# A change to a kernel

A Trainium2 kernel in raw Bass. Each change is traced through the code before it is run; then its result is given, and at the end why.

## The inputs

From the reference program:

~~~python
kernel_name = 'mk_seq_postln_d1_jaxref_r8_6560d0'
~~~

The reference program's inputs, by name, type and shape:

~~~text
L0_attn_x: float32 [8, 1024, 128]
L0_attn_in_proj_w: float32 [128, 772]
L0_attn_conv_w: float32 [4, 512]
L0_attn_conv_b: float32 [512]
L0_attn_norm_w: float32 [256]
L0_attn_out_proj_w: float32 [256, 128]
L0_attn_dt_bias: float32 [4]
L0_attn_A_log: float32 [4]
L0_attn_D: float32 [4]
L0_ffn_router_w: float32 [128, 14]
L0_ffn_rms_w: float32 [14, 128]
L0_ffn_w1: float32 [14, 128, 256]
L0_ffn_w2: float32 [14, 256, 128]
L0_ffn_rms_w_s: float32 [2, 128]
L0_ffn_w1_s: float32 [2, 128, 256]
L0_ffn_w2_s: float32 [2, 256, 128]
~~~

## The kernel

This version passes the check below. Parts that the changes do not touch are left out, as marked.

~~~python
from contextlib import ExitStack
import concourse.bass as bass
from concourse import mybir
F32 = mybir.dt.float32
F32R = mybir.dt.float32r
BF16 = mybir.dt.bfloat16
I32 = mybir.dt.int32
U32 = mybir.dt.uint32
ET = mybir.EngineType
ALU = mybir.AluOpType
ACT = mybir.ActivationFunctionType
AX = mybir.AxisListType
P = 128
BANK = 512
TAPS = 4
TOP_K = 2
LN_EPS = 1e-5
RMS_EPS = 1.1920929e-07
# ... lines 19 to 33 stand in the diff
)
class Once:
    def __init__(self, engine, semaphores):
        self.engine, self.semaphores, self.had = engine, semaphores, {}
    def wait_ge(self, name, value):
        if value > self.had.get(name, 0):
            self.had[name] = value
            self.engine.wait_ge(self.semaphores[name], value)
class BankOrder:
    def __init__(self, banks, uses):
        self.banks, self.uses = banks, uses
        self.place = {use: n for n, use in enumerate(uses)}
    def bank(self, *use):
        return self.banks[self.place[use] % len(self.banks)]
    def before(self, *use):
        n = self.place[use] - len(self.banks)
        return self.uses[n] if n >= 0 else None
def mamba_moe(nc, xT_d, x_d, w_in_d, conv_w_d, conv_b_d, norm_w_d, w_out_d, dt_bias_d, a_log_d,
              d_skip_d, router_d, rms_w_d, w1_d, w2_d, out_d):
    D = xT_d.shape[0]
    TOK = xT_d.shape[1]
    NB = 8
    NC = TOK // P
    CPB = NC // NB
    NT = NC // 4
    TPB = NT // NB
    NH = dt_bias_d.shape[1]
    DI = norm_w_d.shape[1] * P
    HD = DI // NH
    NBLK = conv_b_d.shape[1]
    NE = w1_d.shape[1] // (2 * P)
    NR = router_d.shape[1]
    HB = 2
    NSH = (NE - NR) * HB
    W = 4 * P
    DT_COL = w_in_d.shape[1] - P
# ... lines 70 to 73 left out
    ROW = D + 1
    FIRST, LAST = -AHEAD, NC + 32
# ... lines 76 to 84 left out
    def at(i, lo, n):
        return 0 <= i - lo < n
    def due(i, n):
        t = (i - n) // 4
        return t if (i - n) % 4 == 0 and 0 <= t < NT else None
    def steps_range(c):
        return 0 if c < STEPS[0][1] else 1 if c < STEPS[1][1] else 2
    def kept_upto(c):
        return c + 1 - (c // CPB + 1)
# ... lines 94 to 102 stand in the diff
    act_uses += [("dt", q) for q in range(DTQ[1])]
    for i in range(FIRST, LAST):
        if i == -2:
            act_uses += [("turn", n) for n in turns_of(0)]
            act_uses += [("sums", n) for n in range(3)]
        if i == 1:
            act_uses += [("turn", n) for n in turns_of(1)]
            act_uses += [("sums", 3 + n) for n in range(3)]
        if i == 9:
            act_uses += [("turn", n) for n in turns_of(2)]
            act_uses += [("sums", 6 + n) for n in range(3)]
        if at(i, 1, NC):
# ... lines 115 to 122 stand in the diff
        if due(i, 16) is not None:
            act_uses.append(("xnT", due(i, 16)))
        if due(i, 17) is not None:
            dve_uses.append(("router", due(i, 17)))
        if due(i, 19) is not None:
# ... lines 128 to 144 left out
    with ExitStack() as ctx:
        def sb(name, shape, dt=F32):
            return ctx.enter_context(nc.sbuf_tensor(name, shape, dt))
        xT = sb("xT", [P, TOK])
        x = sb("x", [P, NC, D])
        w_in = sb("w_in", [P, w_in_d.shape[1]])
        conv_w = sb("conv_w", [P, NBLK, TAPS])
        conv_b = sb("conv_b", [P, NBLK])
# ... lines 153 to 161 left out
        ident = sb("ident", [P, P])
# ... lines 163 to 174 left out
        step_decay = sb("step_decay", [P, NC, NH])
        decay_turned = sb("decay_turned", [P, len(TURNS), P])
        into = sb("into", [P, NC, NH])
        outof = sb("outof", [P, NC, NH])
        whole = sb("whole", [P, NC, NH])
# ... lines 180 to 191 stand in the diff
        xdt = [sb(f"xdt{i}", [P, DI + HD]) for i in range(2)]
        xend = [sb(f"xend{i}", [P, DI]) for i in range(2)]
        xskip = sb("xskip", [P, DI])
        state = [sb(f"state{i}", [P, DI]) for i in range(2)]
        state_kept = sb("state_kept", [P, DI])
# ... lines 197 to 202 left out
        g_rs = sb("g_rs", [P, NC])
        gT = [sb(f"gT{i}", [P, DI // P, P]) for i in range(2)]
        bn = sb("bn", [P, NC, 6])
        mv = sb("mv", [P, NC, 2])
        rstd = sb("rstd", [P, NC])
# ... lines 208 to 210 left out
        x_rs = sb("x_rs", [P, NC])
# ... lines 212 to 226 left out
        gsum = sb("gsum", [P, NC])
        gden = sb("gden", [P, NC])
        pick_v = sb("pick_v", [P, NC, TOP_K])
# ... lines 230 to 245 stand in the diff
        w1_now = [carve(HB * P) for _ in range(8)]
        gexp = carve(NC * NR).rearrange("p (c r) -> p c r", c=NC)
        AREA_UNITS = 4 * -(-used[0] // W)
        hidden_r = [hid[i][:] for i in range(4)]
        carve, _ = carver(xT[:])
# ... lines 251 to 256 left out
        carve, _ = carver(mix[0][:].rearrange("p h i -> p (h i)"))
# ... lines 258 to 262 left out
        carve, _ = carver(mix[1][:].rearrange("p h i -> p (h i)"))
# ... lines 264 to 271 left out
        dma_semaphores = (
            [f"{n}_loaded" for n, _, _ in small_params] + [f"xT{b}_loaded" for b in range(NB)]
            + [f"x{b}_loaded" for b in range(NB)] + ["w_in_loaded", "w1_loaded", "w2_loaded", "w1r_loaded", "w2r_loaded",
               "filler_region", "filled", "dispatched0", "dispatched1", "stored", "decay_rows"]
            + [f"decay{b}_loaded" for b in range(len(decay_all))]
            + [f"slots_in{b}" for b in range(len(slots_in))] + [f"returned{b}" for b in range(len(slots_out))]
# ... lines 278 to 284 stand in the diff
        w1_v = w1_d.rearrange("p (e f) -> p e f", e=NE)
        w2_v = w2_d.rearrange("p (e k f) -> p e k f", e=NE, k=HB)
        def released(use):
# ... lines 288 to 294 stand in the diff
                "gram": ("state", n - 1) if n >= 2 else ("mix", n + 1),
            }[kind]
        def regs_of(engine, table, n, width, hi):
            _, vals = nc.values_load_multi_w_load_instructions(
# ... lines 299 to 311 stand in the diff
            e.dma_start(w_in[:], w_in_d).then_inc(S["w_in_loaded"], 16)
            e.dma_start(xT[:, 0:span], xT_d[:, 0:span]).then_inc(S["xT0_loaded"], 16)
            for b in range(NB):
                if b:
                    e.dma_start(xT[:, b * span:(b + 1) * span], xT_d[:, b * span:(b + 1) * span]).then_inc(S[f"xT{b}_loaded"], 16)
                e.dma_start(x[:, b * CPB:(b + 1) * CPB, :], x_d[:, b * CPB:(b + 1) * CPB, :]).then_inc(S[f"x{b}_loaded"], 16)
# ... lines 318 to 320 left out
            on.wait_ge("consts", N_CONSTS)
            e.dma_start(dispatched[NR * REGION:NR * REGION + P, :], filler[:]).then_inc(S["filler_region"], 16)
            def rows_out(n):
                c0, c1 = TURNS[n]
                on.wait_ge("rows_copied", n + 1)
                e.dma_start(decay_rows[c0 * NH:c1 * NH, :], decay_turned[0:(c1 - c0) * NH, n, :]).then_inc(S["decay_rows"], 16)
            for c in range(NC):
# ... lines 328 to 330 left out
                b = c % len(decay_all)
                on.wait_ge("decay_rows", 16 * (1 + max(n for n in range(len(TURNS)) if TURNS[n][0] <= c)))
                on.wait_ge("running", c + 1 - len(decay_all))
# ... lines 334 to 340 stand in the diff
            on.wait_ge("table", 1)
            ends = regs_of(ET.SP, fill_row, 0, NR, NR * REGION)
            for n in range(NR):
                e.dma_start(dispatched[bass.ds(ends[n], P), :], filler[:]).then_inc(S["filled"], 16)
            on.wait_ge("dispatched1", (NT // 2) * 8 * 16)
            on.wait_ge("dispatched0", (NT // 2) * 8 * 16)
# ... lines 347 to 349 left out
            for gr in range(GROUPS):
                b = gr % len(slots_in)
                if gr >= len(slots_in):
                    on.wait_ge("slotsT", gr - len(slots_in) + 1)
                    on.wait_ge(f"returned{(gr - len(slots_in)) % len(slots_out)}", ((gr - len(slots_in)) // len(slots_out) + 1) * 64)
                if gr % 2 == 0:
                    first_rows = regs_of(ET.SP, row_reg, 4 * gr, 8, NR * REGION)
                for n in range(4):
                    e.dma_start(slots_in[b][:, n, :], dispatched[bass.ds(first_rows[4 * (gr % 2) + n], P), :]).then_inc(S[f"slots_in{b}"], 16)
# ... lines 359 to 377 left out
        def pool_program(e):
            on = Once(e, S)
            def const(made):
                made.then_inc(S["consts"])
# ... lines 382 to 388 left out
            on.wait_ge("consts", 1)
# ... lines 390 to 392 left out
            const(e.affine_select(out=ident[:], in_=ones[:], compare_op=ALU.is_equal, fill=0.0, base=0, pattern=[[1, P]], channel_multiplier=-1))
            const(e.memset(filler[:, 0:D], 0.0))
            const(e.iota(filler[:, D:ROW].bitcast(I32), pattern=[[0, 1]], base=NOWHERE, channel_multiplier=0))
            const(e.iota(expert_no_i[:], pattern=[[1, NR]], base=0, channel_multiplier=0))
            const(e.iota(tile_no_i[:], pattern=[[1, 8]], base=0, channel_multiplier=8))
# ... lines 398 to 404 stand in the diff
                base = dst if keep is None else keep
                e.tensor_scalar(base, src, mul, add, ALU.mult, ALU.add).then_inc(S[signal])
# ... lines 407 to 423 stand in the diff
                    power(g_rs[:, 4 * t:4 * t + 4], g_ss[:, 4 * t:4 * t + 4], 1.0 / DI, LN_EPS, "g_rs", t)
                t = due(i, 10)
                if t is not None:
# ... lines 427 to 429 left out
                if t is not None:
                    on.wait_ge("x_squares", 4 * t + 4)
                    power(x_rs[:, 4 * t:4 * t + 4], x_ss[:, 4 * t:4 * t + 4], 1.0 / D, RMS_EPS, "x_rs", t, keep=x_ms[:, 4 * t:4 * t + 4])
                t = due(i, 15)
                if t is not None:
# ... lines 435 to 437 left out
                    e.iota(rows[t % 3][:, :, :, D:ROW].bitcast(I32).rearrange("p k c o -> p k (c o)"), pattern=[[TOK, TOP_K], [P, 4]],
                           base=4 * t * P, channel_multiplier=1).then_inc(S["row_targets"])
                c = i - 2
                if at(i, 2, NC) and c % CPB:
# ... lines 442 to 453 stand in the diff
                        per = 4 if t == NT - 1 else 2
                        for m in range(n * per, min((n + 1) * per, 8)):
                            k, c4 = divmod(m, 4)
                            on.wait_ge("rows_taken", 6 * t + 6)
                            on.wait_ge("xn", 5 * t + 5)
                            on.wait_ge("row_targets", t + 1)
# ... lines 460 to 462 left out
                if at(i, 2, NC):
                    on.wait_ge("d_skip_loaded", 16)
                    on.wait_ge("xb", c + 1)
                    on.wait_ge("y_inside", c)
                    e.tensor_tensor(heads(xskip[:]), heads(xb[c % len(xb)][:, 0:DI]), per_head(d_skip[:]), ALU.mult).then_inc(S["xskip"])
            for gr in range(GROUPS):
                b, sb_ = gr % len(slots_out), gr % len(slots_in)
                on.wait_ge("routed_out", gr + 1)
                on.wait_ge(f"slots_in{sb_}", 64 * (gr // len(slots_in) + 1))
# ... lines 472 to 480 left out
        def tensor_program(e):
            on = Once(e, S)
            def act_bank(*use):
                if (was := act_ring.before(*use)) is not None:
                    on.wait_ge(*released(was))
                return act_ring.bank(*use)
# ... lines 487 to 492 left out
            def dt_raws(group):
                c0, c1 = STEPS[group]
                for q in range(c0 // 4, c1 // 4):
                    on.wait_ge("w_in_loaded", 16)
                    on.wait_ge(f"xT{4 * q // CPB}_loaded", 16)
                    bank = act_bank("dt", q)
                    for c in range(4 * q, 4 * q + 4):
                        mm = e.matmul(bank[:, c % 4 * P:(c % 4 + 1) * P], xT[:, c * P:(c + 1) * P], w_in[:, DT_COL:], start=True, stop=True)
                    mm.then_inc(S["dt_raw"])
            def chunk_sums(group):
                c0, c1 = STEPS[group]
                on.wait_ge("dt_step", DT_CHAIN * (group + 1))
                on.wait_ge("consts", N_CONSTS)
                for n in turns_of(group):
                    t0, t1 = TURNS[n]
                    on.wait_ge("step_decay", group + 1)
                    bank = act_bank("turn", n)
                    e.transpose(bank[0:(t1 - t0) * NH, 0:P], step_decay[:, t0:t1, :].rearrange("p c h -> p (c h)"), ident[:]).then_inc(S["rows_turned"])
                for n, lhs in enumerate((upto, beyond, ones)):
# ... lines 512 to 517 stand in the diff
                    chunk_sums(0)
                if i == 1:
                    chunk_sums(1)
                if i == 9:
                    chunk_sums(2)
                c = i - 1
                if at(i, 1, NC):
                    on.wait_ge(f"xT{c // CPB}_loaded", 16)
                    bank = act_bank("z", c)
# ... lines 527 to 545 stand in the diff
                    bank = act_bank("gT", c)
                    for k in range(DI // P):
                        tr = e.transpose(bank[:, k * P:(k + 1) * P], g[c % len(g)][:, k * P:(k + 1) * P], ident[:])
                    tr.then_inc(S["gT"])
                for u in shared_units(i):
                    if u >= 4:
                        t, c4 = divmod(u - 4, 4)
                        on.wait_ge("hidden_silu", 4 * t + 4)
                        on.wait_ge("w2_loaded", 16)
                        on.wait_ge("shared_added", t)
                        for n in range(NSH):
                            e_no, k = divmod(n, HB)
                            mm = e.matmul(down_bank[:, c4 * P:(c4 + 1) * P], hid[(4 * t + n) % NHID][:, c4 * P:(c4 + 1) * P], w2_shared[:, e_no, k, :],
                                          start=(n == 0), stop=(n == NSH - 1))
                        mm.then_inc(S["down"])
# ... lines 561 to 568 left out
                if at(i, 5, NC):
# ... lines 570 to 572 left out
                    for k in range(DI // P):
                        mm = e.matmul(proj_bank[:, c % 4 * D:(c % 4 + 1) * D], gT[c % 2][:, k, :], w_out[:, k, :], start=(k == 0), stop=(k == DI // P - 1))
                    mm.then_inc(S["out_proj"])
                t = due(i, 16)
                if t is not None:
                    on.wait_ge("xn", 5 * t + 4)
                    bank = act_bank("xnT", t)
                    for k in range(4):
                        tr = e.transpose(bank[:, k * P:(k + 1) * P], rows[t % 3][:, 0, k, 0:D], ident[:])
                    tr.then_inc(S["xnT"])
                t = due(i, 17)
                if t is not None:
# ... lines 585 to 587 left out
                    for k in range(4):
                        mm = e.matmul(bank[:, k * P:(k + 1) * P], xnT[t][:, k * P:(k + 1) * P], router[:], start=True, stop=True)
                    mm.then_inc(S["router_out"])
                t = due(i, 19)
                if t is not None:
# ... lines 593 to 596 left out
                    for c in range(4):
                        mm = e.matmul(bank[:, (c + 1) * NR:n5].rearrange("p (n r) -> p n r", r=NR), ones_b[:],
                                      ch[:, c:c + 1, :].to_broadcast([P, 4 - c, NR]), start=False, stop=(c == 3), skip_group_check=True)
                    mm.then_inc(S["rank"])
                if i == -3:
                    dt_raws(1)
                if i == 3:
                    dt_raws(2)
                if at(i, 0, NC + 2):
# ... lines 606 to 621 stand in the diff
                    for k in range(NH):
# ... lines 623 to 630 stand in the diff
                bank = dve_bank("slotsT", gr)
                for n in range(4):
                    tr = e.transpose(bank[:, n * P:(n + 1) * P], slots_in[b][:, n, 0:D], ident[:])
                tr.then_inc(S["slotsT"])
            def routed_hidden(n2):
                bank = act_bank("routed", n2)
                for n in (2 * n2, 2 * n2 + 1):
# ... lines 638 to 640 left out
                    for k in range(HB):
                        off = (n % 2 * HB + k) * P
                        mm = e.matmul(bank[:, off:off + P], w1_now[b][:, k * P:(k + 1) * P], slotsT[gr % len(slotsT)][:, n % 4 * P:(n % 4 + 1) * P], start=True, stop=True)
                mm.then_inc(S["routed_hidden"])
# ... lines 645 to 649 left out
            for gr in range(GROUPS):
# ... lines 651 to 659 left out
                for n in range(4 * gr, 4 * gr + 4):
                    n2, j = n // 2, n % 4
                    on.wait_ge("routed_silu", n2 + 1)
                    for k in range(HB):
                        off = (n % 2 * HB + k) * P
                        mm = e.matmul(bank[:, j * P:(j + 1) * P], hidden_r[n2 % len(hidden_r)][:, off:off + P],
# ... lines 666 to 669 left out
        def scalar_program(e):
# ... lines 671 to 675 left out
            def dt_exp(group):
# ... lines 677 to 679 left out
            def chunk_decays(group):
# ... lines 681 to 696 left out
            for i in range(FIRST, LAST):
# ... lines 698 to 704 left out
                if at(i, 1, NC):
                    on.wait_ge("z", c + 1)
                    on.wait_ge("gated", c + 1 - len(zs))
                    e.activation(zs[c % len(zs)][:], act_ring.bank("z", c)[:, 0:DI], ACT.Silu).then_inc(S["z_silu"])
                c = i
                if at(i, 0, NC):
                    on.wait_ge("token_major", c + 1)
                    was = c - len(xb)
                    if was >= 0:
                        on.wait_ge("state_add", was + 1)
# ... lines 715 to 737 stand in the diff
                    on.wait_ge("g_squares", c)
                    e.activation(squares_g[:], g[c % len(g)][:], ACT.Square, accum_out=g_ss[:, c:c + 1]).then_inc(S["g_squares"])
                    on.wait_ge("gT", c + 1)
                    on.wait_ge("out_proj", c - 1)
                    e.activation(gT[c % 2][:].rearrange("p k i -> p (k i)"), act_ring.bank("gT", c)[:, 0:DI], ACT.Copy).then_inc(S["gT_copied"])
                for u in shared_units(i):
                    if u < NC:
                        on.wait_ge("hidden", u + 1)
# ... lines 746 to 749 left out
                        e.activation(hid[u % NHID][:], act_ring.bank("hidden", u)[:], ACT.Silu).then_inc(S["hidden_silu"])
                t = due(i, 12)
                if t is not None:
                    on.wait_ge("shift", t + 1)
                    normalise(t, "x1")
                    for c in range(4 * t, 4 * t + 4):
                        on.wait_ge("x1", c + 1)
                        on.wait_ge("x_squares", c)
                        e.activation(squares_x[:], x[:, c, :], ACT.Square, accum_out=x_ss[:, c:c + 1]).then_inc(S["x_squares"])
                t = due(i, 15)
                if t is not None:
                    buf = rows[t % 3]
                    on.wait_ge("x_rs", 2 * t + 2)
# ... lines 763 to 765 left out
                    for c in range(4 * t, 4 * t + 4):
                        e.activation(buf[:, 0, c % 4, 0:D], x[:, c, :], ACT.Copy, scale=x_rs[:, c:c + 1]).then_inc(S["xn"])
                    on.wait_ge("xn", 5 * t + 4)
                    e.activation(buf[:, 1, :, 0:D], buf[:, 0, :, 0:D], ACT.Copy).then_inc(S["xn"])
                t = due(i, 16)
                if t is not None:
# ... lines 772 to 777 stand in the diff
                    dt_exp(2)
            on.wait_ge("gate", 2)
            e.activation(gexp[:], gexp[:], ACT.Exp).then_inc(S["gate_exp"])
            e.activation(pick_v[:], pick_v[:], ACT.Exp).then_inc(S["gate_exp"])
            on.wait_ge("down", NC)
            for n2 in range(2 * GROUPS):
# ... lines 784 to 787 left out
                e.activation(hidden_r[n2 % len(hidden_r)], act_ring.bank("routed", n2)[:], ACT.Silu).then_inc(S["routed_silu"])
# ... lines 789 to 800 left out
        def vector_program(e):
# ... lines 802 to 811 left out
            def steps_of(group):
                c0, c1 = STEPS[group]
                cut = slice(c0, c1)
                bias = dt_bias[:].unsqueeze(1).to_broadcast([P, 4, NH])
# ... lines 816 to 853 left out
                e.scalar_tensor_tensor(t, p, 2.0, v, ALU.mult, ALU.add).then_inc(S["dt_step"])
# ... lines 855 to 857 left out
                e.tensor_tensor(al, t, rates, ALU.mult).then_inc(S["dt_step"])
# ... lines 859 to 862 left out
            def ln_stats(t, n):
# ... lines 864 to 866 left out
                for j, c in enumerate(range(4 * t, 4 * t + 4)):
                    on.wait_ge("ln_stats", 8 * n + j + 1)
                    e.bn_aggr(mv[:, c, :], bn[:, c, :]).then_inc(S["ln_stats"])
                    yield
# ... lines 871 to 884 stand in the diff
                on.wait_ge(f"decay{b}_loaded", 16 * (c // len(decay_all) + 1))
                on.wait_ge("mix", c - 1)
                e.tensor_tensor_scan(flat(running[c % 2]), flat(decay_all[b]), flat(ident_heads[:]), 0.0, ALU.mult, ALU.add).then_inc(S["running"])
                yield
                on.wait_ge("gram", c + 1)
                on.wait_ge("running", c + 1)
                on.wait_ge("y_out", c - 1)
                e.tensor_tensor(mix[c % 2][:], running[c % 2], dve_ring.bank("gram", c)[:, DI:DI + P].unsqueeze(1).to_broadcast([P, NH, P]), ALU.mult).then_inc(S["mix"])
                yield
            def scale_x(c):
                h = c % 2
                on.wait_ge("xb", c + 1)
                on.wait_ge("dt_step", DT_CHAIN * (steps_range(c) + 1))
                on.wait_ge("y_out", c - 1)
                on.wait_ge("xend", c - 1)
                e.tensor_tensor(heads(xdt[h][:, 0:DI]), heads(xb[c % len(xb)][:, 0:DI]), per_head(dt[:, c, :]), ALU.mult).then_inc(S["xdt"])
# ... lines 901 to 912 left out
                    e.tensor_copy(state[c % 2][:], bank[:, 0:DI]).then_inc(S["state"])
                else:
                    on.wait_ge("state_kept", kept_upto(c))
                    e.tensor_tensor(state[c % 2][:], bank[:, 0:DI], state_kept[:], ALU.add).then_inc(S["state"])
# ... lines 917 to 938 left out
            def choose(t):
                c0, cut = 4 * t, slice(4 * t, 4 * t + 4)
                bank = dve_ring.bank("router", t)
                on.wait_ge("router_out", t + 1)
                on.wait_ge("x_rq", t + 1)
                e.tensor_tensor(logits[:, cut, :], bank[:].rearrange("p (c r) -> p c r", c=4)[:, :, 0:NR], x_rq[:, cut].unsqueeze(2).to_broadcast([P, 4, NR]), ALU.mult).then_inc(S["logits"])
                yield
                on.wait_ge("logits", t + 1)
                for c in range(4):
                    e.max(top_v[:, c0 + c, :], logits[:, c0 + c, :]).then_inc(S["top"])
                    yield
                for c in range(4):
                    on.wait_ge("top", 9 * t + c + 1)
                    e.max_index(top_i[:, c, :], top_v[:, c0 + c, :], logits[:, c0 + c, :]).then_inc(S["top"])
                    yield
                on.wait_ge("top", 9 * t + 8)
                on.wait_ge("hot", 3 * t)
                e.tensor_copy(top_f[:], top_i[:, :, 0:TOP_K]).then_inc(S["top"])
                yield
                on.wait_ge("top", 9 * t + 9)
                on.wait_ge("rows_taken", 6 * t)
                for k in range(TOP_K):
                    e.tensor_tensor(hot[:, k], expert_no[:].unsqueeze(1).to_broadcast([P, 4, NR]), top_f[:, :, k:k + 1].to_broadcast([P, 4, NR]), ALU.is_equal).then_inc(S["hot"])
                    yield
                on.wait_ge("hot", 3 * t + 2)
                on.wait_ge("rank", t - 1)
                e.tensor_tensor(chosen[t % 2][:, 0:4, :], hot[:, 0], hot[:, 1], ALU.add).then_inc(S["hot"])
                yield
            def rows_to_take(t):
                bank, n5 = dve_ring.bank("rank", t), 5 * NR
                now, then = next_row[t % 2], next_row[(t + 1) % 2]
                on.wait_ge("rank", t + 1)
                on.wait_ge("consts_cast", 2)
                on.wait_ge("rows_taken", 6 * t)
                e.tensor_tensor(row_of[:], bank[:, 0:4 * NR].rearrange("p (c r) -> p c r", r=NR), now[:].unsqueeze(1).to_broadcast([P, 4, NR]), ALU.add).then_inc(S["rows_taken"])
                yield
                e.tensor_tensor(then[:], bank[:, 4 * NR:n5], now[:], ALU.add).then_inc(S["rows_taken"])
                yield
                on.wait_ge("rows_taken", 6 * t + 1)
                for k in range(TOP_K):
                    e.tensor_tensor(row_hot[:, k], hot[:, k], row_of[:], ALU.mult).then_inc(S["rows_taken"])
                    yield
                on.wait_ge("rows_taken", 6 * t + 4)
                e.tensor_reduce(row_f[:], row_hot[:].rearrange("p k c r -> p (k c) r"), AX.X, ALU.add).then_inc(S["rows_taken"])
                yield
                on.wait_ge("rows_taken", 6 * t + 5)
                if t >= 2:
                    on.wait_ge(f"dispatched{t % 2}", (t // 2) * 128)
                e.tensor_copy(row_u[t % 2][:], row_f[:]).then_inc(S["rows_taken"])
                yield
# ... lines 989 to 1032 left out
            def in_turn(chains, later):
                while chains:
                    chains = [g for g in chains if next(g, g) is not g]
                    next(later, None)
            def run(chain):
                for _ in chain:
                    pass
# ... lines 1040 to 1049 stand in the diff
                    on.wait_ge("w1_loaded", 16)
                    on.wait_ge("rms_w_loaded", 16)
                    for n in range(NE - NR):
                        e.tensor_scalar(w1_shared[:, n], w1_shared[:, n], rms_w[:, NR + n:NR + n + 1], None, ALU.mult).then_inc(S["w1_scaled"])
                t = due(i, 15)
                if t is not None:
                    on.wait_ge("x_rs", 2 * t + 2)
                    e.tensor_tensor(x_rq[:, 4 * t:4 * t + 4], x_ms[:, 4 * t:4 * t + 4], x_rs[:, 4 * t:4 * t + 4], ALU.mult).then_inc(S["x_rq"])
# ... lines 1058 to 1065 stand in the diff
                if at(i, 3, NC):
                    chains.append(gate_y(i - 3))
                if due(i, 18) is not None:
                    chains.append(choose(due(i, 18)))
# ... lines 1070 to 1075 stand in the diff
                if t is not None:
                    on.wait_ge("out_proj", 4 * t + 4)
                    on.wait_ge("g_rs", 2 * t + 2)
                    on.wait_ge(f"x{4 * t // CPB}_loaded", 16)
                    for n in range(4):
                        c = 4 * t + n
                        e.scalar_tensor_tensor(x[:, c, :], proj_bank[:, n * D:(n + 1) * D], g_rs[:, c:c + 1], x[:, c, :], ALU.mult, ALU.add).then_inc(S["residual"])
# ... lines 1083 to 1087 left out
                for u in shared_units(i):
                    if u >= 4 and u % 4 == 3:
# ... lines 1090 to 1092 left out
                        e.tensor_tensor(x[:, 4 * t:4 * t + 4, :], down_bank[:].rearrange("p (c d) -> p c d", c=4), x[:, 4 * t:4 * t + 4, :], ALU.add).then_inc(S["shared_added"])
# ... lines 1094 to 1199 left out
~~~

## The check

Each version is built for the chip and then run in the instruction-level simulator with its race detector on. The run must end, and the outputs must be finite and agree with the reference within bounds. A version can fail by a data race, a semaphore race, a deadlock, NaN or inf, wrong values, a read of memory that it has not written, or a refusal by the build. The simulator fills memory that was never written with NaN and refuses most reads of bytes that still belong to an earlier tile. The race detector takes semaphore waits and drains, with what follows from them, as order. Queue order serves between TensorE's matmuls and transposes, except in the row-tile case below; on another engine it does not order a compute instruction's write after an earlier compute instruction's read, whatever the distance. It also counts as data races, when nothing orders them, two engines on one PSUM bank and 32-partition quadrant, reads included; two matmuls from different row tiles of one tiling mode into one bank and quadrant; and two Pool instructions in which different Q7 cores both read or both write the same 16 partitions, the cores being counted from each operand's start partition. A wait on an engine's compute instruction covers its earlier compute instructions. Most reads of SBUF or PSUM bytes last written under another tensor's name are refused, padding included.

## Change 1, to the kernel above

~~~diff
--- before.py
+++ after.py
@@ -19,15 +19,15 @@
 GATE_EPS = 1e-9
 A_FLOOR = -200.0
 LOG1P_TERMS = 8
-AHEAD = 5
+AHEAD = 6
 LAG = 32
 COMPUTE_SEMAPHORES = (
-    "consts", "halo", "tail", "state_kept", "xskip", "g_rs", "rstd", "x_rs", "row_targets",
+    "consts", "state_kept", "xskip", "g_rs", "rstd", "x_rs", "row_targets",
     "consts_cast", "w_out_scaled", "rate_negated", "dt_raw_added", "dt_step", "conv", "running", "state",
     "xdt", "xend", "mix", "y_carried", "y_inside", "y_sum", "gated", "residual", "ln_stats", "shift", "x_rq",
     "logits", "top", "hot", "rows_taken", "shared_added", "w1_scaled", "table", "slots_turned", "w1_picked",
     "routed_out", "gate", "routed_added",
-    "rate", "dt_exp", "chunk_decays", "step_decay", "rows_copied", "xbc_raw", "xbc_silu", "z_silu", "g_squares", "x_squares", "xb",
+    "rate", "dt_exp", "chunk_decays", "step_decay", "rows_copied", "conv_first", "xbc_silu", "z_silu", "g_squares", "x_squares", "xb",
     "gT_copied", "x1", "x2", "xn", "xnT_copied", "hidden_silu", "routed_silu", "gate_exp", "second_scaled",
     "dt_raw", "chunk_sums", "rows_turned", "xbc", "z", "token_major", "gram", "state_add", "y_out", "gT",
     "out_proj", "xnT", "router_out", "rank", "hidden", "down", "slotsT", "routed_hidden", "routed_down",
@@ -94,9 +94,29 @@
     def shared_units(i):
         past = lambda i: max(0, i - LAG) if i < DRAIN else DRAIN - LAG + 2 * (i - DRAIN)
         return [u for u in range(past(i), past(i + 1)) if u < NC + 4]
-    def conv_unit(i, ahead):
-        u = i + ahead
-        return u if 0 <= u < NT * NBLK else None
+    SEQ = CPB * P
+    conv_units, conv_at = [], []
+    for half in range(2):
+        for k in range(NBLK):
+            conv_units.append((0, k, half * W, W))
+            conv_at.append(FIRST + half * NBLK + k)
+    for b in range(1, NB):
+        for k in range(NBLK):
+            conv_units.append((b, k, 0, SEQ))
+            conv_at.append(2 + k if b == 1 else b * CPB - 9 + 2 * k)
+    unit_at = {i: u for u, i in enumerate(conv_at)}
+    late_tap = [u >= 2 * NBLK and i + 1 not in unit_at for u, i in enumerate(conv_at)]
+    def conv_unit(i, ago):
+        return unit_at.get(i - ago)
+    def conv_done(i):
+        for ago in (1, 2):
+            u = conv_unit(i, ago)
+            if u is not None and late_tap[u] == (ago == 2):
+                return u
+        return None
+    def units_upto(c, k):
+        b = c // CPB
+        return (b + 1) * NBLK + k + 1 if b else (NBLK if c % CPB >= W // P else 0) + k + 1
     def turns_of(group):
         return [n for n, (c0, c1) in enumerate(TURNS) if STEPS[group][0] <= c0 < STEPS[group][1]]
     act_uses, dve_uses = [], []
@@ -115,8 +135,6 @@
             act_uses.append(("z", i - 1))
         if at(i, 0, NC):
             act_uses.append(("xb", i))
-        if conv_unit(i, AHEAD) is not None:
-            act_uses.append(("xbc", conv_unit(i, AHEAD)))
         if at(i, 4, NC):
             act_uses.append(("gT", i - 4))
         act_uses += [("hidden", u) for u in shared_units(i) if u < NC]
@@ -180,12 +198,9 @@
         decay_area = sb("decay_area", [P, 7, NH, P])
         decay_all = [decay_area[:, i] for i in range(5)]
         running = [decay_area[:, 5 + i] for i in range(2)]
-        w1_routed = decay_area[:].rearrange("p n h i -> p (n h i)")[:, 0:NR * HB * P].rearrange("p (e f) -> p e f", e=NR)
-        raw = [sb(f"raw{i}", [P, TAPS - 1 + W]) for i in range(3)]
-        tail = sb("tail", [P, NBLK, TAPS - 1])
-        xbcT_area = sb("xbcT_area", [P, 2, NBLK, W])
+        xbcT_area = sb("xbcT_area", [P, 2, NBLK, SEQ])
         xbcT = [xbcT_area[:, i] for i in range(2)]
-        w2_routed = xbcT_area[:].rearrange("p n k i -> p (n k i)")[:, 0:NR * HB * D].rearrange("p (e f) -> p e f", e=NR)
+        w1_routed, w2_routed = (xbcT_area[:, n].rearrange("p k i -> p (k i)")[:, 0:NR * HB * P].rearrange("p (e f) -> p e f", e=NR) for n in range(2))
         zs = [sb(f"zs{i}", [P, DI]) for i in range(3)]
         xb = [sb(f"xb{i}", [P, DI + P]) for i in range(4)]
         mix = [sb(f"mix{i}", [P, NH, P]) for i in range(2)]
@@ -230,16 +245,18 @@
         NHID = 2 * NSH - 1
         hid = [sb(f"hid{i}", [P, W]) for i in range(NHID)]
         dt_raw, dt_s, dt_p, dt_q = (hid[i][:, 0:NC * NH].rearrange("p (c h) -> p c h", h=NH) for i in range(4))
-        banks = [ctx.enter_context(nc.psum_tensor(f"bank{i}", [P, BANK], F32)) for i in range(8)]
-        act_ring, dve_ring = BankOrder(banks[0:3], act_uses), BankOrder(banks[3:6], dve_uses)
-        proj_bank, down_bank = banks[6], banks[7]
+        conv_bank = ctx.enter_context(nc.psum_tensor("conv_bank", [P, SEQ], F32))
+        banks = [ctx.enter_context(nc.psum_tensor(f"bank{i}", [P, BANK], F32)) for i in range(6)]
+        act_ring, dve_ring = BankOrder(banks[0:2], act_uses), BankOrder(banks[2:4], dve_uses)
+        proj_bank, down_bank = banks[4], banks[5]
         def carver(area):
             at = [0]
             def carve(n):
                 at[0] += n
                 return area[:, at[0] - n:at[0]]
             return carve, at
-        slots_in = [sb(f"slots_in{i}", [P, 4, ROW]) for i in range(9)]
+        carve, _ = carver(decay_area[:].rearrange("p n h i -> p (n h i)"))
+        slots_in = [carve(4 * ROW).rearrange("p (n d) -> p n d", n=4) for _ in range(6)]
         carve, used = carver(xT[:])
         slots_out = [carve(W) for _ in range(3)]
         slotsT = [carve(W) for _ in range(3)]
@@ -278,7 +295,7 @@
             + [f"picked{b}" for b in range(len(picked))])
         S = {n: ctx.enter_context(nc.semaphore(n)) for n in (*COMPUTE_SEMAPHORES, *dma_semaphores)}
         block = ctx.enter_context(nc.Block())
-        N_CONSTS = 20
+        N_CONSTS = 19
         flat = lambda ap: ap.rearrange("p h i -> p (h i)")
         heads = lambda ap: ap.rearrange("p (h e) -> p h e", h=NH)
         per_head = lambda s: s.unsqueeze(2).to_broadcast([P, NH, HD])
@@ -288,7 +305,7 @@
             kind, n = use
             return {
                 "dt": ("dt_raw_added", n + 1), "sums": ("chunk_decays", n + 1), "turn": ("rows_copied", n + 1), "z": ("z_silu", n + 1),
-                "xb": ("xb", n + 1), "xbc": ("xbc_raw", 2 * n + 2), "gT": ("gT_copied", n + 1), "hidden": ("hidden_silu", n + 1),
+                "xb": ("xb", n + 1), "gT": ("gT_copied", n + 1), "hidden": ("hidden_silu", n + 1),
                 "xnT": ("xnT_copied", n + 1), "routed": ("routed_silu", n + 1),
                 "router": ("logits", n + 1), "rank": ("rows_taken", 6 * n + 2), "out": ("y_inside", n + 1),
                 "slotsT": ("slots_turned", n + 1), "down": ("routed_out", n + 1),
@@ -299,13 +316,19 @@
                 table[n // 8:n // 8 + 1, 0:width], engines=(engine,), min_val=0, max_val=hi,
                 skip_runtime_bounds_check_because="worked out from counts")
             return vals
-        def xbc_free(on, t, k):
-            if t >= 0:
-                on.wait_ge("token_major" if k < 2 else "gram", 4 * t + 4)
+        def xbc_free(on, b, k):
+            if b >= 0:
+                past = CPB * (b + 1)
+                on.wait_ge("token_major" if k < 2 else "gram", past)
                 if k == 2:
-                    on.wait_ge("token_major", 4 * t + 4)
+                    on.wait_ge("token_major", past)
                 if k == 3:
-                    on.wait_ge("y_out", 4 * t + 4)
+                    on.wait_ge("y_out", past)
+        def conv_source(u):
+            b, k, lo, n = conv_units[u]
+            if n == SEQ:
+                return 0
+            return W if lo or u % 2 else 0
         @block.sync
         def sync_program(e):
             on = Once(e, S)
@@ -334,7 +357,7 @@
                 src = decay_rows[c * NH:(c + 1) * NH, :].unsqueeze(0).to_broadcast([P, NH, P])
                 e.dma_start(decay_all[b], src).then_inc(S[f"decay{b}_loaded"], 16)
             for k in range(NBLK):
-                xbc_free(on, NT - 1, k)
+                xbc_free(on, NB - 1, k)
             e.dma_start(w2_routed, w2_d[:, 0:NR * HB * D].rearrange("p (e f) -> p e f", e=NR)).then_inc(S["w2r_loaded"], 16)
             on.wait_ge("mix", NC)
             e.dma_start(w1_routed, w1_v[:, 0:NR]).then_inc(S["w1r_loaded"], 16)
@@ -398,7 +421,6 @@
             on.wait_ge("consts", 15)
             const(e.tensor_copy(expert_no[:], expert_no_i[:]))
             const(e.tensor_copy(tile_no[:], tile_no_i[:]))
-            const(e.memset(tail[:], 0.0))
             const(e.memset(decay_turned[:, :, 0:1], 0.0))
             const(e.tensor_copy(ident_heads[:], ident[:].unsqueeze(1).to_broadcast([P, NH, P])))
             def power(dst, src, mul, add, signal, n, keep=None):
@@ -407,17 +429,6 @@
                 on.wait_ge(signal, 2 * n + 1)
                 e.tensor_tensor(dst, base, neg_half[:, 0:src.shape[1]], ALU.pow).then_inc(S[signal])
             for i in range(FIRST, LAST):
-                u = conv_unit(i, AHEAD)
-                if u is not None:
-                    t, k = divmod(u, NBLK)
-                    r = raw[u % len(raw)]
-                    on.wait_ge("conv", 3 * (u - len(raw) + 1))
-                    if t % TPB == 0:
-                        on.wait_ge("tail", u - len(raw) + 1)
-                        e.memset(r[:, 0:TAPS - 1], 0.0).then_inc(S["halo"])
-                    else:
-                        on.wait_ge("tail", u - NBLK + 1)
-                        e.tensor_copy(r[:, 0:TAPS - 1], tail[:, k, :]).then_inc(S["halo"])
                 t = due(i, 8)
                 if t is not None:
                     on.wait_ge("g_squares", 4 * t + 4)
@@ -442,12 +453,6 @@
                     on.wait_ge("state", c)
                     on.wait_ge("chunk_decays", 3 * steps_range(c) + 3)
                     e.tensor_tensor(heads(state_kept[:]), heads(state[(c - 1) % 2][:]), per_head(whole[:, c, :]), ALU.mult).then_inc(S["state_kept"])
-                u = conv_unit(i, AHEAD - 1)
-                if u is not None:
-                    k = u % NBLK
-                    on.wait_ge("xbc_raw", 2 * u + 1)
-                    on.wait_ge("halo", u + 1)
-                    e.tensor_copy(tail[:, k, :], raw[u % len(raw)][:, W:W + TAPS - 1]).then_inc(S["tail"])
                 for n in range(4):
                     t = due(i, 21 + n)
                     if t is not None:
@@ -512,6 +517,19 @@
                     bank = act_bank("sums", 3 * group + n)
                     e.matmul(bank[:, 0:(c1 - c0) * NH], lhs[:], a_log_step[:, c0:c1, :].rearrange("p c h -> p (c h)"),
                              start=True, stop=True).then_inc(S["chunk_sums"])
+            def project_xbc(u):
+                b, k, lo, n = conv_units[u]
+                at, x0, w = conv_source(u), b * SEQ + lo, w_in[:, DI + k * P:DI + (k + 1) * P]
+                on.wait_ge("w_in_loaded", 16)
+                on.wait_ge(f"xT{b}_loaded", 16)
+                done = u - 1 if u < NBLK else u
+                on.wait_ge("conv", 3 * done)
+                on.wait_ge("conv_first", done)
+                if lo:
+                    e.matmul(conv_bank[:, at - (TAPS - 1):at], w, xT[:, x0 - (TAPS - 1):x0], start=True, stop=True)
+                for m in range(0, n, W):
+                    mm = e.matmul(conv_bank[:, at + m:at + m + W], w, xT[:, x0 + m:x0 + m + W], start=True, stop=True)
+                mm.then_inc(S["xbc"])
             dt_raws(0)
             for i in range(FIRST, LAST):
                 if i == -2:
@@ -527,19 +545,12 @@
                     e.matmul(bank[:, 0:DI], xT[:, c * P:(c + 1) * P], w_in[:, 0:DI], start=True, stop=True).then_inc(S["z"])
                 c = i
                 if at(i, 0, NC):
-                    t, off = c // 4, (c % 4) * P
+                    b, off = c // CPB, (c % CPB) * P
                     bank = act_bank("xb", c)
                     for k in range(3):
-                        on.wait_ge("xbc_silu", NBLK * t + k + 1)
-                        tr = e.transpose(bank[:, k * P:(k + 1) * P], xbcT[t % 2][:, k, off:off + P], ident[:])
+                        on.wait_ge("xbc_silu", units_upto(c, k))
+                        tr = e.transpose(bank[:, k * P:(k + 1) * P], xbcT[b % 2][:, k, off:off + P], ident[:])
                     tr.then_inc(S["token_major"])
-                u = conv_unit(i, AHEAD)
-                if u is not None:
-                    t, k = divmod(u, NBLK)
-                    on.wait_ge("w_in_loaded", 16)
-                    on.wait_ge(f"xT{t // TPB}_loaded", 16)
-                    bank = act_bank("xbc", u)
-                    e.matmul(bank[:], w_in[:, DI + k * P:DI + (k + 1) * P], xT[:, t * W:(t + 1) * W], start=True, stop=True).then_inc(S["xbc"])
                 c = i - 4
                 if at(i, 4, NC):
                     on.wait_ge("gated", c + 1)
@@ -606,16 +617,16 @@
                     bank = dve_bank("gram", i)
                     c, cs = i, i - 2
                     if c < NC:
-                        t, off = c // 4, (c % 4) * P
-                        o = xbcT[t % 2]
-                        on.wait_ge("xbc_silu", NBLK * t + 4)
+                        off = (c % CPB) * P
+                        o = xbcT[c // CPB % 2]
+                        on.wait_ge("xbc_silu", units_upto(c, 3))
                         e.matmul(bank[:, DI:DI + P], o[:, 2, off:off + P], o[:, 3, off:off + P], start=True, stop=True).then_inc(S["gram"])
                     if cs >= 0:
                         on.wait_ge("xend", cs + 1)
                         e.matmul(bank[:, 0:DI], xb[cs % len(xb)][:, DI:DI + P], xend[cs % 2][:], start=True, stop=True).then_inc(S["state_add"])
                 c = i - 2
                 if at(i, 2, NC):
-                    t, off, h = c // 4, (c % 4) * P, c % 2
+                    off, h = (c % CPB) * P, c % 2
                     on.wait_ge("mix", c + 1)
                     on.wait_ge("xdt", c + 1)
                     bank = dve_bank("out", c)
@@ -623,8 +634,11 @@
                         mm = e.matmul(bank[:, k * HD:k * HD + P], mix[h][:, k, :], xdt[h][:, k * HD:k * HD + P], start=True, stop=True)
                     if c % CPB:
                         on.wait_ge("state", c)
-                        mm = e.matmul(bank[:, DI:2 * DI], xbcT[t % 2][:, 3, off:off + P], state[(c - 1) % 2][:], start=True, stop=True)
+                        mm = e.matmul(bank[:, DI:2 * DI], xbcT[c // CPB % 2][:, 3, off:off + P], state[(c - 1) % 2][:], start=True, stop=True)
                     mm.then_inc(S["y_out"])
+                u = conv_unit(i, 0)
+                if u is not None:
+                    project_xbc(u)
             def turn_slots(gr):
                 b = gr % len(slots_in)
                 on.wait_ge(f"slots_in{b}", 64 * (gr // len(slots_in) + 1))
@@ -715,23 +729,12 @@
                         on.wait_ge("xdt", was + 1)
                         on.wait_ge("xskip", was + 1)
                     e.activation(xb[c % len(xb)][:], act_ring.bank("xb", c)[:, 0:3 * P], ACT.Copy).then_inc(S["xb"])
-                u = conv_unit(i, AHEAD - 2)
+                u = conv_done(i)
                 if u is not None:
-                    t, k = divmod(u, NBLK)
+                    b, k, lo, n = conv_units[u]
                     on.wait_ge("conv", 3 * u + 3)
-                    e.activation(xbcT[t % 2][:, k, :], xbcT[t % 2][:, k, :], ACT.Silu).then_inc(S["xbc_silu"])
-                u = conv_unit(i, AHEAD)
-                if u is not None:
-                    t, k = divmod(u, NBLK)
-                    bank = act_ring.bank("xbc", u)
-                    on.wait_ge("xbc", u + 1)
-                    on.wait_ge("conv", 3 * (u - len(raw) + 1))
-                    on.wait_ge("tail", u - len(raw) + 1)
-                    e.activation(raw[u % len(raw)][:, TAPS - 1:], bank[:], ACT.Copy).then_inc(S["xbc_raw"])
-                    on.wait_ge("conv_w_loaded", 16)
-                    on.wait_ge("conv_b_loaded", 16)
-                    xbc_free(on, t - 2, k)
-                    e.activation(xbcT[t % 2][:, k, :], bank[:], ACT.Identity, scale=conv_w[:, k, 0:1], bias=conv_b[:, k:k + 1]).then_inc(S["xbc_raw"])
+                    o = xbcT[b % 2][:, k, lo:lo + n]
+                    e.activation(o, o, ACT.Silu).then_inc(S["xbc_silu"])
                 c = i - 4
                 if at(i, 4, NC):
                     on.wait_ge("gated", c + 1)
@@ -772,6 +775,16 @@
                     on.wait_ge("xnT", t + 1)
                     on.wait_ge("z", 4 * t + 4)
                     e.activation(xnT[t], act_ring.bank("xnT", t)[:], ACT.Copy).then_inc(S["xnT_copied"])
+                u = conv_unit(i, 0)
+                if u is not None:
+                    b, k, lo, n = conv_units[u]
+                    source = conv_source(u)
+                    on.wait_ge("xbc", u + 1)
+                    on.wait_ge("conv_w_loaded", 16)
+                    on.wait_ge("conv_b_loaded", 16)
+                    xbc_free(on, b - 2, k)
+                    e.activation(xbcT[b % 2][:, k, lo:lo + n], conv_bank[:, source:source + n], ACT.Identity, scale=conv_w[:, k, 0:1],
+                                 bias=conv_b[:, k:k + 1]).then_inc(S["conv_first"])
                 if i == -3:
                     dt_exp(1)
                 if i == 3:
@@ -871,14 +884,16 @@
             def ln_shift(t, n):
                 on.wait_ge("rstd", 2 * n + 2)
                 e.scalar_tensor_tensor(shift[:, 4 * t:4 * t + 4], mv[:, 4 * t:4 * t + 4, 0], -1.0, rstd[:, 4 * t:4 * t + 4], ALU.mult, ALU.mult).then_inc(S["shift"])
-            def conv_taps(u):
-                t, k = divmod(u, NBLK)
-                r, o = raw[u % len(raw)], xbcT[t % 2]
-                on.wait_ge("xbc_raw", 2 * u + 2)
-                on.wait_ge("halo", u + 1)
-                for n in range(TAPS - 1):
-                    on.wait_ge("conv", 3 * u + n if n else 0)
-                    e.scalar_tensor_tensor(o[:, k, :], r[:, n:n + W], conv_w[:, k, TAPS - 1 - n:TAPS - n], o[:, k, :], ALU.mult, ALU.add).then_inc(S["conv"])
+            def conv_taps(u, taps):
+                b, k, lo, n = conv_units[u]
+                source = conv_source(u)
+                on.wait_ge("conv_first", u + 1)
+                for back in taps:
+                    on.wait_ge("conv", 3 * u + back - 1)
+                    skip = 0 if lo else back
+                    o = xbcT[b % 2][:, k, lo + skip:lo + n]
+                    e.scalar_tensor_tensor(o, conv_bank[:, source + skip - back:source + n - back], conv_w[:, k, back:back + 1], o,
+                                           ALU.mult, ALU.add).then_inc(S["conv"])
                     yield
             def gram_then_mix(c):
                 b = c % len(decay_all)
@@ -1040,10 +1055,6 @@
             later = iter(())
             run(steps_of(0))
             for i in range(FIRST, LAST):
-                if i == -3:
-                    later = steps_of(1)
-                if i == 3:
-                    later = steps_of(2)
                 if i in (1, 9):
                     run(later)
                 if i == 8:
@@ -1058,8 +1069,12 @@
                 if at(i, 3, NC):
                     next_state(i - 3)
                 chains = []
-                if conv_unit(i, AHEAD - 1) is not None:
-                    chains.append(conv_taps(conv_unit(i, AHEAD - 1)))
+                u = conv_unit(i, 2)
+                if u is not None and late_tap[u]:
+                    chains.append(conv_taps(u, (TAPS - 1,)))
+                u = conv_unit(i, 1)
+                if u is not None:
+                    chains.append(conv_taps(u, range(1, TAPS - 1 if late_tap[u] else TAPS)))
                 if at(i, 1, NC):
                     chains.append(gram_then_mix(i - 1))
                     chains.append(scale_x(i - 1))
@@ -1070,6 +1085,9 @@
                 if due(i, 20) is not None:
                     chains.append(rows_to_take(due(i, 20)))
                 in_turn(chains, later)
+                if i in (-3, 3):
+                    later = steps_of(1 if i < 0 else 2)
+                    next(later)
                 if i == 4 * (NT - 1) + 20:
                     tables()
                 t = due(i, 8)
~~~

### Trace

1. Hunks, in order.
- AHEAD becomes 6. Semaphores halo, tail and xbc_raw go, and conv_first arrives.
- A conv unit table (`conv_at`, `late_tap`, `units_upto`) replaces one unit per step.
- The "xbc" uses leave `act_uses`.
- raw and tail go. xbcT grows to SEQ columns, and w1_routed and w2_routed become its two halves.
- A two-bank `conv_bank` is added. `act_ring` drops from 3 banks to `banks[0:2]`, `dve_ring` from 3 to `banks[2:4]`; proj and down move.
- slots_in becomes 6 carvings of decay_area.
- N_CONSTS is 19, `released` loses xbc, and `xbc_free` goes by sequence.
- Pool loses its halo, tail and tail-memset work.
- Tensor gains `project_xbc` at the end of a step, and its xbcT indexing changes.
- Scalar moves the first tap to the end of a step. Vector reads taps from PSUM, possibly over two steps.
- `later` is now created after `in_turn`.

2. Shapes. D = 128 follows from `xT` being [P, TOK] with `D = xT_d.shape[0]`. DI = 256, because xb is DI+P wide and is filled from `0:3*P`. NBLK = 4. `P <= 2*HD` with the xdt width fits HD = 64, so NH = 4. SEQ = CPB*P, and the two-half scheme implies 1024, so CPB = 8 and NC = 64. conv_bank takes 2 banks, and with six others the total is 8, which fits.

3. Conv units. `conv_at` is -6..-3, -2..1, 2..5, then 7,9,11,13, 15,17,... up to 53. Does unit 4 (lo = 512) overwrite data still being read? It writes its halo at 509:512 and its main part at 512:1024. `done = u` gives waits conv >= 12 and conv_first >= 4, so all readers of units 0..3 are finished. Units 0..3 alternate banks, and `done = u-1` covers the unit two earlier. Tap arithmetic: for lo = 0, back = 3, source 0:1021 goes to output 3:1024 with equal lengths and weight conv_w[back], which matches the old 3-n. For lo = 512, 509:1021 reads the halo just projected. Each tap takes one PSUM and one SBUF tensor, which the Trainium skill's PSUM page allows.

4. Late taps. Unit 11 at step 5 is late, since 6 is absent. Vector runs taps 1,2 at step 6 and tap 3 at step 7, where unit 12's projection waits conv >= 36. Vector at step 7 needs nothing of that projection. Silu follows by `conv_done` at step 7. No cycle here.

5. Storage. slots_in takes 6*516 = 3096 words of decay_area's 3584. Its loads come after the Sync `on.wait_ge("mix", NC)`, and mix follows every scan of decay_all. w2_routed lands in half 1 (b = 7) after `xbc_free(on, NB - 1, k)`, and w1_routed in half 0 once token_major, gram and y_out are at 64. SBUF shrinks overall: +16 KiB for xbcT against about 24 KiB released. N_CONSTS drops by one with the one removed `const(e.memset(tail...))`.

6. `later`. The first `next(later)` must add the dt banks that Tensor's `dt_raws` waits for. Where the first yield of `steps_of` stands is in left-out lines, so this stays open.

7. dve_ring on two banks. Release of a bank now concerns the use two places back instead of three. For a "gram" use the table says ("state", n-1); whether `dve_bank` also waits for mix is in left-out lines. The router use can be followed from printed lines.

At i = 17 the printed use-building code does `dve_uses.append(("router", 0))`. The lines up to there append no gram or out use for that step, so gram 17 and out 15 can only come after it. Tensor takes the same step in the order router 0, gram 17, out 15 (`c = i - 2`). If the list follows that order, `before("out", 15)` with two banks is router 0.

8. Is the release of router 0 available by then? `"router": ("logits", n + 1)` makes Tensor wait logits >= 1 before the out 15 matmuls. logits is incremented in `choose(0)`, appended to Vector's chains when `due(i, 18)` holds, so in Vector step 18.

Does Vector step 18 reach `choose(0)` without out 15? Chains are appended as conv taps, `gram_then_mix(17)`, `scale_x(17)`, `gate_y(15)`, `choose(0)`. `in_turn` advances each once in that order. The first stretch of `scale_x(17)` has `on.wait_ge("y_out", c - 1)`, that is y_out >= 16. Count 16 is reached only by the increment after out 15, since out c brings y_out to c+1. Vector therefore blocks on y_out 16 before tracing logits, while Tensor blocks on logits 1 before producing y_out 16.

9. Does the left-out order of gram and out rescue it? If the list were router 0, out 15, gram 17, then gram 17 would follow router 0 in its bank and wait logits >= 1. In Tensor's order gram 17 also carries `state_add` for cs = 15. Vector step 18 starts with `next_state(15)`, which adds that very product, and out 15 is issued after gram 17 on Tensor anyway. The cycle stands either way.

Could an earlier Vector step have produced logits? No: `choose` is the only printed incrementer, run at step 18. Did three banks avoid this? Router 0 plus three is the first gram or out use of step 18, and Vector step 18 needs none of those, so it reaches logits. The narrowed ring creates the cycle.

10. Remaining places. Rank at i = 19 is released by `rows_taken` in Vector step 20. Two places on is again a use of step 19, while `scale_x(19)` needs y_out 18 from out 17. It is the same trap, met later. In act_ring, uses are released by Scalar in the same step in matching order, for instance z then gT. slots_in at 6 with slots_out 3 keeps its waits on slotsT and returned.

11. Weighing. The conv bank reuse, the halo and the aliased storage are closed by their waits. The open points are the first yield of `steps_of` and the body of `dve_bank`. The cycle among Tensor step 17, logits 1 and y_out 16 does not depend on timing and comes ahead of any output. The forecast is a run that stops with Tensor and Vector waiting on each other at about step 17/18.

Verdict before the run: it deadlocks (chance of passing: 6 in 100).

### Result

The version deadlocked.

~~~text
DeadlockException: Deadlock detected!
simulate(): machine quiescent with 28 timeline(s) still parked — deadlock:
  Core 0: PE waits for DVE, DVE waits for ACT, ACT waits for PE.
  Core 0: PE is stuck at I-3638 (Matmult, kernel.py:634): logits (Sem126) is 0 and must be >= 1. DVE I-11645 (TensorTensor, kernel.py:959) would add 1, but comes 8 instructions after I-11632, where DVE is stuck; 15 more instructions would add to it.
  Core 0: DVE is stuck at I-11632 (EventSemaphore, just before kernel.py:895): conv_first (Sem143) is 17 and must be >= 18. ACT I-9298 (Activation, kernel.
~~~

## Trying a fix

Steps 7, 8 and 10 found this. PE, at line 634 in out 15, wants logits 1; DVE stops in step 18 on conv_first 18, one chain ahead of `scale_x(17)`. ACT's cut entry fits unit 17, projected after out 15. `choose` and `rows_to_take` must precede `next_state` and the chains.

~~~diff
--- before.py
+++ after.py
@@ -1067,4 +1067,8 @@
                     on.wait_ge("x_rs", 2 * t + 2)
                     e.tensor_tensor(x_rq[:, 4 * t:4 * t + 4], x_ms[:, 4 * t:4 * t + 4], x_rs[:, 4 * t:4 * t + 4], ALU.mult).then_inc(S["x_rq"])
+                if due(i, 18) is not None:
+                    run(choose(due(i, 18)))
+                if due(i, 20) is not None:
+                    run(rows_to_take(due(i, 20)))
                 if at(i, 3, NC):
                     next_state(i - 3)
@@ -1081,8 +1085,4 @@
                 if at(i, 3, NC):
                     chains.append(gate_y(i - 3))
-                if due(i, 18) is not None:
-                    chains.append(choose(due(i, 18)))
-                if due(i, 20) is not None:
-                    chains.append(rows_to_take(due(i, 20)))
                 in_turn(chains, later)
                 if i in (-3, 3):
~~~

Router t is issued in Tensor step 4t+17 and rank t in step 4t+19, both ahead of the stalled matmuls. Vector now consumes each at the start of its next step, before it needs y_out, state_add or conv_first from behind them. Both generators carry their own waits, so running them alone should add no race. Two-bank use by slotsT and down near the end, partly in left-out lines, could still hide a fault. Chance of passing: 71 in 100.

The patched version passed the check.

The run confirms the new order, though not on a chip. The patch cures the deadlock but adds more order than needed: only logits and the first two rows_taken counts must come early, so whole generators lose their interleaving. "one chain ahead of `scale_x(17)`" is false: `gram_then_mix(17)` lies between. Nor need `next_state` follow: gram 17, which carries its product, is issued before out 15. No run tested either generator's move alone.

## Why change 1 failed

The rule comes from the code: each engine takes its waits in program order, so the release of a bank has to be issued before any wait that depends on work queued behind the bank's next use. With three banks router 0's bank was next used by gram 18, which step 18 of Vector does not need, so the late `choose` was harmless. A chip would hang too: the code's semaphore waits form the cycle.

The trace in hindsight. Steps 7 and 8 decided it. Step 8 is false in "Vector therefore blocks on y_out 16": Vector stops earlier, in `conv_taps(17)`, for want of unit 17's first tap. Step 11 repeats it with "The cycle among Tensor step 17, logits 1 and y_out 16"; the reported cycle also runs through ACT. The y_out 16 wait in `scale_x(17)` is real and would close a second cycle.

Steps 6 and 7 left `steps_of` and `dve_bank` open as unprinted. The failing run confirms the logits wait and, with PE stopped in out 15, the order router 0, gram 17, out 15, whose lines are left out; its progress past i = 9 shows that the early `later` work did not block. Step 10 is too wide in "In act_ring, uses are released by Scalar": a dt use is released by `dt_raw_added`, which step 6 itself ties to Vector's `steps_of`. The failing run did not reach the rank trap of step 10; the patched version removes that by running `rows_to_take` before the chains of its step.

To carry over. When a ring of PSUM banks shrinks, recount which use now waits on each release, and check that the releasing engine issues that release before any wait that depends on work queued behind the blocked use, including waits routed through a third engine.
